# A change to a kernel

A Trainium2 kernel in raw Bass. Each change is traced through the code before it is run; then its result is given, and at the end why.

## The inputs

From the reference program:

~~~python
kernel_name = 'mk_seq_postln_d1_jaxref_r4_b59cee'
_drawn_inputs = setup_inputs
def setup_inputs(seed: int=0):
    np.random.seed(seed)
    _w = jnp.asarray
    def _L0_attn_setup():
        import jax, jax.numpy as jnp
        import numpy as np
        IN_FEATURES = 512
        HEAD_NUM = 64
        D = IN_FEATURES // HEAD_NUM
        SCALE = float(np.sqrt(D))
        key = jax.random.key(seed)
        ks = jax.random.split(key, 9)
        F = IN_FEATURES
        x = jax.random.normal(ks[0], (4, 256, F), dtype=jnp.float32)
        w = lambda k: jax.random.normal(k, (F, F), dtype=jnp.float32) * 0.02
        b = lambda k: jax.random.normal(k, (F,), dtype=jnp.float32) * 0.01
        return {'x': x, 'Wq': w(ks[1]), 'bq': b(ks[2]), 'Wk': w(ks[3]), 'bk': b(ks[4]), 'Wv': w(ks[5]), 'bv': b(ks[6]), 'Wo': w(ks[7]), 'bo': b(ks[8])}
    _L0_attn_in = _L0_attn_setup()
    def _L0_ffn_setup():
        import jax, jax.numpy as jnp
        import numpy as np
        TOPK = 6
        CAP = 256
        ROUTE_SCALE = 1.0
        key = jax.random.key(seed)
        k = jax.random.split(key, 6)
        B, T, C = (2, 512, 512)
        E, H, HS = (64, 64, 128)
        std = 0.01
        return {'x': jax.random.normal(k[0], (B, T, C), jnp.float32), 'w_gate': jax.random.normal(k[1], (C, E), jnp.float32) * std, 'w_shared_up': jax.random.normal(k[2], (C, 2 * HS), jnp.float32) * std, 'w_shared_down': jax.random.normal(k[3], (HS, C), jnp.float32) * std, 'w_up': jax.random.normal(k[4], (E, C, 2 * H), jnp.float32) * std, 'w_down': jax.random.normal(k[5], (E, H, C), jnp.float32) * std}
    _L0_ffn_in = _L0_ffn_setup()
    _d = {'L0_attn_x': _L0_attn_in['x'], 'L0_attn_Wq': _L0_attn_in['Wq'], 'L0_attn_bq': _L0_attn_in['bq'], 'L0_attn_Wk': _L0_attn_in['Wk'], 'L0_attn_bk': _L0_attn_in['bk'], 'L0_attn_Wv': _L0_attn_in['Wv'], 'L0_attn_bv': _L0_attn_in['bv'], 'L0_attn_Wo': _L0_attn_in['Wo'], 'L0_attn_bo': _L0_attn_in['bo'], 'L0_ffn_w_gate': _L0_ffn_in['w_gate'], 'L0_ffn_w_shared_up': _L0_ffn_in['w_shared_up'], 'L0_ffn_w_shared_down': _L0_ffn_in['w_shared_down'], 'L0_ffn_w_up': _L0_ffn_in['w_up'], 'L0_ffn_w_down': _L0_ffn_in['w_down']}
    _x0 = _d['L0_attn_x']
    _d['L0_attn_x'] = jax.random.normal(jax.random.fold_in(jax.random.key(seed), 1), (1, 2048, 512), dtype=_x0.dtype)
    del _x0
    return _d
def setup_inputs(seed=0):
    import zlib
    import numpy as np
    out = dict(_drawn_inputs(seed))
    spreads = {}
    factors = {'L0_attn_Wq': 8.0,
     'L0_attn_bq': 8.0,
     'L0_attn_Wk': 8.0,
     'L0_attn_bk': 8.0,
     'L0_attn_Wv': 7.693,
     'L0_attn_bv': 8.0,
     'L0_attn_Wo': 6.288,
     'L0_attn_bo': 5.907,
     'L0_ffn_w_gate': 8.0,
     'L0_ffn_w_shared_up': 8.0,
     'L0_ffn_w_shared_down': 8.0,
     'L0_ffn_w_up': 8.0,
     'L0_ffn_w_down': 8.0}
    for name, (base, spread) in spreads.items():
        noise = np.random.default_rng([zlib.crc32(name.encode()), seed]).standard_normal(out[name].shape)
        drawn = base * np.exp(spread * noise) if base else spread * noise
        out[name] = jnp.asarray(drawn.astype(out[name].dtype))
    for name, factor in factors.items():
        out[name] = (out[name] * factor).astype(out[name].dtype)
    return out
~~~

## The kernel

This version passes the check below. Parts that the changes do not touch are left out, as marked.

~~~python
from contextlib import ExitStack
import numpy as np
import concourse.bass as bass
from concourse import mybir
F32 = mybir.dt.float32
F32R = mybir.dt.float32r
BF16 = mybir.dt.bfloat16
U32 = mybir.dt.uint32
ALU = mybir.AluOpType
ACT = mybir.ActivationFunctionType
AX = mybir.AxisListType
P = 128
BANK = 512
def ticks():
    now = [0]
    def to(n):
        while now[0] < n:
            now[0] += 1
            yield
# ... lines 20 to 24 left out
def build(nc, x, x_t, Wq, bq, Wk, bk, Wv, bv, Wo, bo, w_gate, w_sup, w_sdown, w_up, w_down, out):
    _, T, C = x.shape
    D = 64
    H = C // D
    SCALE = float(np.sqrt(8.0))
    E = w_gate.shape[2]
# ... lines 31 to 35 left out
    QC = 256
    QT = QC // P
    NCH = T // QC
# ... lines 39 to 45 left out
    with ctx:
        def sb(name, shape, dt=F32, stack=ctx):
            return stack.enter_context(nc.sbuf_tensor(name, shape, dt))
        def sem(name):
            return ctx.enter_context(nc.semaphore(name))
        def hbm(name, shape, dt=F32):
            return nc.dram_tensor(name, shape, dt).ap()
# ... lines 53 to 58 left out
        pv_acc = ctx.enter_context(nc.psum_tensor("pv_acc", [P, BANK], F32))
        misc = ctx.enter_context(nc.psum_tensor("misc", [P, BANK], F32))
        ident = sb("ident", [P, P])
# ... lines 62 to 79 left out
        q_hi.append(sb("q_hi1", [P, 2 * BANK], F32R, early))
        q_lo.append(sb("q_lo1", [P, 2 * BANK], F32R, early))
# ... lines 82 to 87 left out
        before = sb("before", [P, P], BF16, att)
# ... lines 89 to 91 left out
        row_min = sb("row_min", [P, 2, QT, 2], F32, att)
        row_sum = sb("row_sum", [P, 2, QT, 2], F32, att)
        row_total = sb("row_total", [P, QT], F32, att)
# ... lines 95 to 107 left out
        prob = sb("prob", [P, 2, QT, T], F32, att)
        p_hi = [sb(f"p_hi{i}", [P, 4, QC], F32R, att) for i in range(2)]
        p_lo = [sb(f"p_lo{i}", [P, 4, QC], F32R, att) for i in range(2)]
        q_stack = [sb(f"q_stack{i}", [P, 2, QC], F32R, att) for i in range(2)]
        scaled = sb("scaled", [P, QC], F32, att)
        moved = sb("moved", [P, QC], F32, att)
        feats = sb("feats", [P, H // 2, QC], F32, att)
        resid = [sb(f"resid{i}", [P, WITH], F32, att) for i in range(QT)]
# ... lines 116 to 136 left out
        row_inv = sb("row_inv", [P, QT, 2 * D], F32, att)
# ... lines 138 to 147 left out
        rows_behind = [sb(f"rows_behind_{part}", [P, KC, CAP], F32R, behind) for part in ("hi", "lo")]
# ... lines 149 to 152 left out
        up_pairs.append(sb(f"up_pair{NB // 2 - 1}", [P, 2, KC, 2 * HE]))
# ... lines 154 to 166 left out
        NP, ND = 13 + DEFER, 6
        rows_hi.append(sb("rows_hi2", [P, KC, CAP], F32R, moe))
        rows_lo.append(sb("rows_lo2", [P, KC, CAP], F32R, moe))
        up_pairs += [sb(f"up_pair{i}", [P, 2, KC, 2 * HE], F32, moe) for i in range(NB // 2, 11)]
        down_w += [sb(f"down_w{i}", [2 * HE, C], F32, moe) for i in range(NB // 2, ND)]
        up_pairs += [sb(f"up_pair{i}", [P, 2, KC, 2 * HE], F32, moe) for i in range(11, 13)]
        moe.close()
        rows_hi.append(rows_behind[0])
        rows_lo.append(rows_behind[1])
        LATE_ROWS = (0, 1, 3)
        NG, BY_PE = 7, 3
        got = [sb(f"got{i}", [P, TOPK, C]) for i in range(NG)]
        f_stats = hid[0][:, 0:12].rearrange("p (t n) -> p t n", t=2)
        f_mv = hid[0][:, 12:12 + 2 * NT].rearrange("p (t n) -> p t n", n=2)
        f_rstd, f_shift = (hid[0][:, 44 + i * NT:44 + (i + 1) * NT] for i in range(2))
        g_const, g_lo, g_vlo, g_join, g_bias, g_root, g_count = (sem(f"pool_{n}") for n in (
            "const", "p_lo", "v_lo", "join", "bias", "root", "count"))
        g_wlo, g_froot, v_uplo = sem("pool_up_lo"), sem("pool_final_root"), sem("dve_up_lo")
        p_k, p_q, p_v = (sem(f"pe_{n}") for n in ("k", "q", "v"))
        p_scores, p_turned, p_pv, p_spread = (sem(f"pe_{n}") for n in ("scores", "turned", "pv", "spread"))
# ... lines 187 to 193 stand in the diff
            "x_lo", "w_lo", "k_lo", "q_lo", "v_add", "v_lo"))
        v_min, v_lo, v_sum, v_inv, v_scaled, v_feats = (sem(f"dve_{n}") for n in (
            "min", "p_lo", "sum", "inverse", "evacuated", "feats"))
        v_resid, v_norm = sem("dve_resid"), sem("dve_norm")
        v_meas, v_route = [sem(f"dve_measure{j}") for j in range(2)], [sem(f"dve_route{j}") for j in range(2)]
        v_suplo, v_rlo, v_gate, v_hid, v_base = (sem(f"dve_{n}") for n in (
            "sup_lo", "rows_lo", "gate", "hid", "base"))
        v_acc, v_fin, a_out = sem("dve_acc"), sem("dve_final"), sem("act_out")
        a_diag, p_comb, v_rowat, v_code = sem("act_diag"), sem("pe_combined"), sem("dve_row_at"), sem("dve_code")
        d_x = [sem(f"dma_x{i}") for i in range(KC + 3)]
        d_w = [sem(f"dma_w{i}") for i in range(KC + 2)]
        d_bias, d_bv, d_once, d_wo, d_zero, d_sup = (sem(f"dma_{n}") for n in (
            "bias", "bv", "once", "wo", "zero", "sup"))
        d_qst, d_q = [sem(f"dma_q_store{i}") for i in range(2)], [sem(f"dma_q{i}") for i in range(2)]
        d_moved, d_feats, d_st, d_st_late = (sem(f"dma_{n}") for n in ("moved", "feats", "x1_store", "x1_store_late"))
        d_scat = [sem(f"dma_scatter{j}") for j in range(2)]
        d_resid = [sem(f"dma_resid{j}") for j in range(QT)]
        SH = NT // 2 - DEFER
        NI = SH + E
        for d in range(DEFER):
            unused = base[:, 2 * (SH - 1 + d):2 * (SH + d), :].rearrange("p t n -> p (t n)")
            up_pairs.append(unused.rearrange("p (g k h) -> p g k h", g=2, k=KC))
        d_r, d_up = [sem(f"dma_rows{b}") for b in range(NB)], [sem(f"dma_up{b}") for b in range(NP)]
        d_down = [sem(f"dma_down{b}") for b in range(ND)]
        d_yzero, d_fill = sem("dma_y_zero"), sem("dma_zero_block")
        d_y = [sem(f"dma_y{b}") for b in range(NY)]
        d_got = [sem(f"dma_got{i}") for i in range(NG)]
        d_last = [sem(f"dma_got_last{i}") for i in range(3)]
        d_o, v_last = sem("dma_out"), sem("dve_last")
        STEPS, LAG = 4, 6
        LAST = NCH * H * STEPS
# ... lines 225 to 239 left out
        for s in range(LAST + LAG):
            takes += ([("turn", s - LAG)] if s >= LAG else []) + ([("scores", s)] if s < LAST else [])
# ... lines 242 to 252 left out
        def wait_bank(e, take, bank):
# ... lines 254 to 266 left out
            elif kind == "turn" and n % 2:
                e.wait_ge(a_copy, n // 2 + 1)
# ... lines 269 to 315 left out
        AHEAD, K_ROUTE, END = NB - 1, 16, NCH - 1
        P0, P1 = 14, 38
# ... lines 318 to 329 left out
        def attention_over(e):
            e.wait_ge(p_scores, LAST)
            e.wait_ge(p_pv, LAST)
# ... lines 333 to 339 left out
        def head_used(e, h):
            e.wait_ge(p_scores, (END * H + h) * STEPS + STEPS)
# ... lines 342 to 347 left out
        def bank_of(c, j):
            return pv_acc if c == END and j else misc
        def after(n, part):
            return 3 * (n + LEAD) + part
# ... lines 352 to 371 left out
        def load_rows(e, n):
# ... lines 373 to 378 left out
            elif n >= SH:
                rows_free(e, b, n - SH)
                if n < SH + NB:
                    for j in range(2):
                        e.wait_ge(d_scat[j], 16 * TOPK * NCH)
# ... lines 384 to 390 left out
        def load_up(e, pair):
# ... lines 392 to 396 left out
            elif pair >= NB // 2:
                attention_over(e)
                if pair == 10:
                    head_out(e, NCH * H - 1)
                if 11 <= pair < 13:
                    e.wait_ge(p_proj, 2 * NCH)
# ... lines 403 to 406 left out
                if pair == 12:
                    for j in range(2):
                        e.wait_ge(v_route[j], K_ROUTE * NCH)
# ... lines 410 to 414 left out
        def load_down(e, pair):
            b = pair % ND
            if pair < ND:
                attention_over(e)
                if pair >= NB // 2:
                    head_out(e, NCH * H - 1)
# ... lines 421 to 423 left out
        LAST_TILE, BESIDE, PIECES = NT - 1, NT - 4, 3
        FINAL = [range(t, t + 2) for t in range(0, BESIDE, 2)] + [range(t, t + 1) for t in range(BESIDE, NT)]
        part_of = {u: n for n, part in enumerate(FINAL) for u in part}
# ... lines 427 to 441 left out
        def sync(e):
# ... lines 443 to 465 left out
            e.dma_start(zero_hbm.rearrange("p (u n) -> p u n", n=ZW), zeros[:, :].unsqueeze(1).to_broadcast(
# ... lines 467 to 469 left out
            for n in range(8):
                pair, g = divmod(n, 2)
                e.wait_ge(v_qlo, n + 1)
                for part, src in ((0, q_hi[g]), (1, q_lo[g])):
                    e.dma_start(q_hbm[pair, part, :, g * 2 * BANK:(g + 1) * 2 * BANK],
# ... lines 475 to 477 left out
            def load_q(m):
# ... lines 479 to 481 left out
                src = q_hbm[h // 2, :, (h % 2) * D:(h % 2 + 1) * D, c * QC:(c + 1) * QC].rearrange("s c q -> c s q")
                for half in (slice(0, D), slice(D, P)):
# ... lines 484 to 494 left out
            def chunk_end(c):
# ... lines 496 to 498 left out
                yield from to(P1)
                store_x1(2 * c + 1, 1)
                yield from to(P1 + 30)
            def load_resid(c, j):
# ... lines 503 to 507 left out
                e.dma_start(rows_of_chunk(c, j), x_tiles[c * QT + j]).then_inc(d_resid[j], 16)
            def load_for_shared(s):
# ... lines 510 to 512 left out
                elif s == 23:
                    for j in range(QT):
# ... lines 515 to 523 left out
            for s in range(LAST + LAG + 2):
                if s < LAST and s % STEPS == STEPS - 1 and s // STEPS + 2 < NCH * H:
                    load_q(s // STEPS + 2)
                side_step(jobs)
                mv, uv = divmod(s - LAG - 1, STEPS)
                if mv >= 0 and uv == STEPS - 1:
                    e.wait_ge(v_scaled, mv + 1)
                    e.dma_start(moved[0:D, :], scaled[D:P, :]).then_inc(d_moved, 16)
                    if mv % H == H - 1 and mv // H < END:
                        jobs.append(chunk_end(mv // H))
                mj, uj = divmod(s - LAG - 2, STEPS)
                if mj >= 0 and uj == STEPS - 1 and mj % 2:
                    e.wait_ge(g_join, mj + 1)
                    e.dma_start(feats[D:P, (mj % H) // 2, :], moved[0:D, :]).then_inc(d_feats, 16)
# ... lines 538 to 541 left out
                load_for_shared(s - END * H * STEPS)
                if s == STEPS:
                    e.wait_ge(v_vadd, NS)
                    e.dma_start(wo_sb[:, :, :], Wo[:, :, :]).then_inc(d_wo, 16)
                elif 2 * STEPS <= s < 2 * STEPS + E - Z_EARLY:
                    zero_disp(range(Z_EARLY + s - 2 * STEPS, Z_EARLY + s - 2 * STEPS + 1))
# ... lines 548 to 589 left out
        def gpsimd(e):
            e.memset(ident[:, :], 0.0).then_inc(g_const, 1)
            e.wait_ge(g_const, 1)
            e.affine_select(out=ident[:, :], in_=ident[:, :], compare_op=ALU.not_equal, fill=1.0, base=0,
# ... lines 594 to 605 left out
            for g in range(NS):
                e.wait_ge(a_vhi, 2 * g + 2)
                src = v_plain[g % 2][:, 0, :].rearrange("p (h c) -> p h c", h=H)
                e.tensor_tensor(v_pair[:, 2 * g, :, D:P], src, v_pair[:, 2 * g, :, 0:D].bitcast(F32),
# ... lines 610 to 624 left out
                    e.wait_ge(v_code, 2 * c + j + 1)
                e.indirect_dma_start(
                    disp_hbm, bass.IndirectOffsetOnAxis(scat[j][:, k:k + 1], 0), sent_of_chunk(c, j), None,
                    bounds_check=E * CAP - 1, oob_is_err=False).then_inc(d_scat[j], 16)
            def chunk_end(c):
                to = ticks()
                yield from to(10)
                root(c, 0)
                yield from to(P0 + 1)
                root(c, 1)
                yield from to(P0 + 15)
                count(c, 0)
                yield from to(P1)
                e.wait_ge(v_route[0], K_ROUTE * c + 12)
                if c == 0:
                    e.wait_ge(d_zero, 16 * E)
                scatter(c, 0, 0)
                scatter(c, 0, 1)
                yield from to(P1 + 2)
                scatter(c, 0, 2)
                scatter(c, 0, 3)
# ... lines 646 to 652 stand in the diff
                    if k == 0:
                        e.wait_ge(v_route[1], K_ROUTE * c + 12)
                    scatter(c, 1, k)
                    scatter(c, 1, k + 1)
            def last_end(c):
                to = ticks()
                yield from to(after(-1, 1))
                root(c, 0)
                root(c, 1)
                yield from to(after(0, 0))
                count(c, 0)
                for j in range(2):
                    yield from to(after(0, 1 + j))
                    e.wait_ge(v_route[j], K_ROUTE * c + 12)
                    for k in range(TOPK):
                        scatter(c, j, k)
            jobs = []
            for s in range(LAST + LAG + 2):
                r = s - LAG
                if 0 <= r < LAST and r % 2:
                    m, u = divmod(r, STEPS)
                    e.wait_ge(a_copy, r // 2 + 1)
                    e.tensor_tensor(p_lo[1][:, 2:4, :], prob[:, m % 2, :, (4 * u + 2) * P:(4 * u + 4) * P],
                                    p_hi[1][:, 2:4, :].bitcast(F32), ALU.subtract).then_inc(g_lo, 1)
                side_step(jobs)
                mv, uv = divmod(s - LAG - 1, STEPS)
                if mv >= 0 and uv == STEPS - 1 and mv % H == H - 1 and mv // H < END:
                    jobs.append(chunk_end(mv // H))
# ... lines 681 to 684 left out
                if s - END * H * STEPS in (31, 33):
                    bias_resid(END, (s - END * H * STEPS - 31) // 2)
                mj, uj = divmod(s - LAG - 2, STEPS)
                if mj >= 0 and uj == STEPS - 1:
# ... lines 689 to 691 left out
                    target = moved[0:D, :] if mj % 2 else feats[0:D, (mj % H) // 2, :]
                    e.tensor_tensor(target, scaled[0:D, :], moved[0:D, :], ALU.add).then_inc(g_join, 1)
# ... lines 694 to 720 left out
            for n, part in enumerate(FINAL):
                tiles = slice(part.start, part.stop)
                if LAST_TILE in part:
# ... lines 724 to 727 left out
                e.tensor_tensor(f_rstd[:, tiles], f_mv[:, tiles, 1], half_neg[:, :].to_broadcast([P, len(part)]),
# ... lines 729 to 731 left out
        def scalar(e):
            def split_weights(i):
# ... lines 734 to 737 left out
                e.activation(w_hi[m % 2][:, ks, :], w_raw[m][:, ks, :], ACT.Copy).then_inc(a_whi, 1)
            def split_x(i):
                g, ks = x_piece(i)
                e.wait_ge(d_x[i], 16)
                e.activation(x_hi[:, 4 * g:4 * g + 4, ks, :].rearrange("p t k q -> p k t q"),
                             x_raw[g][:, ks, :].rearrange("p k (t q) -> p k t q", t=4), ACT.Copy).then_inc(a_xhi, 1)
# ... lines 744 to 748 left out
            for n in range(8):
# ... lines 750 to 753 left out
                for odd in range(2):
                    hi = slice(odd * D, (odd + 1) * D)
# ... lines 756 to 770 left out
            for g in range(NS):
# ... lines 772 to 775 left out
                for t in range(2):
                    e.activation(v_pair[:, 2 * g + t, :, 0:D],
                                 v_plain[g % 2][:, t, :].rearrange("p (h c) -> p h c", h=H),
                                 ACT.Copy).then_inc(a_vhi, 1)
            constants_in(e)
            def flip_x1(c, j):
# ... lines 782 to 786 left out
                e.activation(routing_of(c, j).x1_t[:, :, :], bank_of(c, j)[:, :].rearrange("p (k q) -> p k q", k=KC),
                             ACT.Copy).then_inc(a_x1t, 1)
# ... lines 789 to 792 left out
            def chunk_end(c):
# ... lines 794 to 798 left out
                yield from to(P1 + 2)
                flip_x1(c, 1)
                yield from to(P1 + 4)
                raise_score(c, 1)
                yield from to(P1 + 30)
            def last_end(c):
                to = ticks()
                yield from to(after(-1, 2))
                flip_x1(c, 0)
                raise_score(c, 0)
                yield from to(after(0, 1))
                flip_x1(c, 1)
                yield from to(after(0, 2))
                raise_score(c, 1)
            jobs = []
            for s in range(LAST + LAG + 2):
                r = s - LAG
                m, u = divmod(r, STEPS)
                if 0 <= r < LAST:
# ... lines 818 to 820 left out
                        e.wait_ge(p_pv, r - 1)
                    for half in range(2):
                        two = slice(2 * half, 2 * half + 2)
                        e.wait_ge(p_turned, 2 * r + half + 1)
                        e.activation(p_hi[b][:, two, :], view[:, two, :], ACT.Copy).then_inc(a_phi, 1)
                    if u % 2:
                        e.activation(prob[:, m % 2, :, (4 * u + 2) * P:(4 * u + 4) * P], view[:, 2:4, :],
                                     ACT.Copy).then_inc(a_copy, 1)
                side_step(jobs)
                mv, uv = divmod(s - LAG - 1, STEPS)
                if mv >= 0 and uv == STEPS - 1 and mv % H == H - 1 and mv // H < END:
                    jobs.append(chunk_end(mv // H))
                if s == LAST + 4:
                    e.wait_ge(d_sup, 32)
                    head_used(e, H - 1)
                    e.activation(sup_hi[:, :, :], sup_w[:, :, :], ACT.Copy).then_inc(a_suphi, 1)
                if 3 <= s < LAST + 3:
                    me, ue = divmod(s - 3, STEPS)
                    half, j = divmod(ue, QT)
                    e.wait_ge(v_min, 4 * me + 2 + j + 1)
                    keys = prob[:, me % 2, j, half * HALF:(half + 1) * HALF]
# ... lines 842 to 847 stand in the diff
                for f in flips_at(n):
                    e.wait_ge(p_flip, f + 1)
                    if f >= LEAD:
                        e.wait_ge(p_up, f - LEAD + 1)
                    e.activation(rows_hi[f % LEAD][:, :, :],
                                 slot_of_take("flip", f)[:, :].rearrange("p (k q) -> p k q", k=KC),
                                 ACT.Copy).then_inc(a_rhi, 1)
                for g in split_at(n):
                    e.wait_ge(d_up[g // 2 % NP], 16 * (g // 2 // NP + 1))
                    if g >= NU:
                        e.wait_ge(p_up, SH + g - NU + 1)
                    e.activation(up_hi[g % NU][:, :, :], up_w(g), ACT.Copy).then_inc(a_uphi, 1)
                side_step(jobs)
                i = n + 1
                if 0 <= i < NI:
                    o = i % 2
                    width, gate = up_parts(i)[:2]
                    e.wait_ge(p_up, i + 1)
                    if i >= 2:
                        e.wait_ge(v_hid, i - 1)
                    if i < SH:
# ... lines 869 to 872 left out
                for i in outputs_at(n):
                    e.wait_ge(p_down, y_pair(i))
                    y_free(e, i)
                    e.activation(y_out[i % NY][:, :, :],
                                 slot_of_take("down", i)[:, :].rearrange("p (t n) -> p t n", t=2),
                                 ACT.Copy).then_inc(a_y, 1)
                side_step(jobs)
            for d in range(DEFER):
                e.wait_ge(p_flip, NI + d + 1)
                e.wait_ge(p_up, NI)
                e.activation(rows_hi[LATE_ROWS[d]][:, :, :],
                             slot_of_take("flip", NI + d)[:, :].rearrange("p (k q) -> p k q", k=KC),
                             ACT.Copy).then_inc(a_rhi, 1)
# ... lines 886 to 890 left out
            def make_diag(u):
                if u >= 2:
                    e.wait_ge(p_comb, u - 1)
                for i, k in enumerate(by_pe(u)):
                    e.activation(diag(u, i), ident[:, :], ACT.Copy, scale=weight_of[:, u, k:k + 1]).then_inc(a_diag, 1)
# ... lines 896 to 916 left out
        def up_parts(n):
# ... lines 918 to 921 left out
            bank = (pv_acc, misc)[odd]
            return HE, bank[0:HE, 0:CAP], bank[HE:2 * HE, 0:CAP], hid[pair % 2][odd * HE:(odd + 1) * HE, :]
        def vector(e):
# ... lines 925 to 942 left out
            for n in range(8):
                g, pair = divmod(n, H // 2)
                tok = slice(g * 2 * BANK, (g + 1) * 2 * BANK)
                for odd in range(2):
                    h, hi, lo = 2 * pair + odd, slice(odd * D, (odd + 1) * D), slice((1 - odd) * D, (2 - odd) * D)
# ... lines 948 to 963 left out
            def add_v(g):
# ... lines 965 to 968 left out
                e.tensor_tensor(v_plain[g % 2][:, :, :],
                                slot_of_take("v", g)[:, :].rearrange("p (t n) -> p t n", t=2),
                                bv_all.unsqueeze(1).to_broadcast([P, 2, C]), ALU.add).then_inc(v_vadd, 1)
            def low_v(g):
                e.wait_ge(a_vhi, 2 * g + 2)
                e.tensor_tensor(v_pair[:, 2 * g + 1, :, D:P],
                                v_plain[g % 2][:, 1, :].rearrange("p (h c) -> p h c", h=H),
                                v_pair[:, 2 * g + 1, :, 0:D].bitcast(F32), ALU.subtract).then_inc(v_vlo, 1)
# ... lines 977 to 998 left out
            def score_experts(c, j):
# ... lines 1000 to 1003 left out
                e.reciprocal(own.score[:, :], own.score[:, :]).then_inc(done, 1)
            def choose(c, j):
# ... lines 1006 to 1012 left out
            def mark(c, j):
# ... lines 1014 to 1016 left out
                e.tensor_tensor(
                    own.onehot[:, :, :], iota_e[:, :].unsqueeze(1).to_broadcast([P, TOPK, E]),
                    own.top_f[:, :].unsqueeze(2).to_broadcast([P, TOPK, E]), ALU.is_equal).then_inc(done, 1)
            def mark_any(c, j):
# ... lines 1021 to 1026 left out
            def write_codes(c, j):
# ... lines 1028 to 1030 left out
            def pick_rank(c, j):
                own, done = routing_of(c, j), v_route[j]
                e.wait_ge(p_rank, 2 * c + j + 1)
                e.tensor_tensor(own.onehot[:, :, :], own.onehot[:, :, :],
                                bank_of(c, j)[:, 0:E].unsqueeze(1).to_broadcast([P, TOPK, E]),
                                ALU.mult).then_inc(done, 1)
            def find_place(c, j):
# ... lines 1038 to 1040 left out
            def find_slots(c, j):
                own, done, at = routing_of(c, j), v_route[j], K_ROUTE * c
                e.wait_ge(done, at + 9)
                e.tensor_scalar(own.over[:, :], own.place[:, :], float(CAP), float(SKIP), ALU.is_ge,
                                ALU.mult).then_inc(done, 1)
                e.scalar_tensor_tensor(out=own.slot_f[:, :], in0=own.top_f[:, :], scalar=float(CAP),
                                       in1=own.place[:, :], op0=ALU.mult, op1=ALU.add).then_inc(done, 1)
                e.wait_ge(done, at + 11)
                e.wait_ge(d_scat[j], 16 * TOPK * c)
                e.tensor_tensor(scat[j][:, :], own.slot_f[:, :], own.over[:, :], ALU.add).then_inc(done, 1)
            def sum_top(c, j):
                own, done, at = routing_of(c, j), v_route[j], K_ROUTE * c
                e.tensor_reduce(own.top_sum[:, :], own.top[:, 0:TOPK], AX.X, ALU.add).then_inc(done, 1)
                e.wait_ge(done, at + 13)
                e.reciprocal(own.top_sum[:, :], own.top_sum[:, :]).then_inc(done, 1)
            def share(c, j):
                own, done, at = routing_of(c, j), v_route[j], K_ROUTE * c
                e.wait_ge(done, at + 14)
                e.tensor_scalar(own.top[:, 0:TOPK], own.top[:, 0:TOPK], own.top_sum[:, 0:1], None,
                                ALU.mult).then_inc(done, 1)
            def keep_weights(c, j):
                own = routing_of(c, j)
                e.wait_ge(v_route[j], K_ROUTE * c + 15)
# ... lines 1064 to 1079 stand in the diff
                yield from to(after(-1, 0))
                weigh(NCH * H // 2 - 1)
                yield from to(after(-1, 1))
                add_resid(c, 0)
                measure(c, 0)
                normalize(c, 0)
                add_resid(c, 1)
                measure(c, 1)
                for j, choice, slots in ((0, after(-1, 2), after(-1, 2)), (1, after(0, 1), after(0, 2))):
                    yield from to(choice)
                    if j == 0:
                        normalize(c, 1)
                    for part in (score_experts, choose, mark, mark_any, write_codes):
                        part(c, j)
                    yield from to(slots)
                    for part in (pick_rank, find_place, find_slots):
                        part(c, j)
                yield from to(after(1, 1))
                for j in range(2):
                    for part in (sum_top, share, keep_weights):
                        part(c, j)
            def chunk_end(c):
# ... lines 1102 to 1113 left out
                yield from to(P1)
                normalize(c, 1)
                yield from to(P1 + 4)
                keep_weights(c, 0)
                yield from route(c, 1, to, P1)
                yield from to(P1 + 28)
                keep_weights(c, 1)
                yield from to(P1 + 30)
            jobs = []
            for s in range(LAST + LAG + 2):
                side_step(jobs)
                r = s - LAG
                m, u = divmod(r, STEPS)
                if 0 <= r < LAST:
                    b = u % 2
                    view = slot_of_take("turn", r)[:, :].rearrange("p (t q) -> p t q", t=4)
                    for half in range(2 - u % 2):
                        two = slice(2 * half, 2 * half + 2)
                        e.wait_ge(a_phi, 2 * r + half + 1)
                        e.tensor_tensor(p_lo[b][:, two, :], view[:, two, :], p_hi[b][:, two, :].bitcast(F32),
                                        ALU.subtract).then_inc(v_lo, 1)
                mv, uv = divmod(s - LAG - 1, STEPS)
                if mv >= 0 and uv == STEPS - 1:
                    e.wait_ge(p_pv, 4 * mv + 4)
                    if mv:
                        head_out(e, mv - 1)
                    e.tensor_copy(scaled[:, :], pv_acc[:, 0:QC]).then_inc(v_scaled, 1)
                    if mv % H == H - 1 and mv // H < END:
                        jobs.append(chunk_end(mv // H))
                if r >= 10 and r % 8 == 3:
                    weigh(r // 8 - 1)
                if s == LAST + 5:
                    e.wait_ge(a_suphi, 1)
                    e.tensor_tensor(sup_lo[:, :, :], sup_w[:, :, :], sup_hi[:, :, :].bitcast(F32),
                                    ALU.subtract).then_inc(v_suplo, 1)
                if s < LAST:
                    ms, us = divmod(s, STEPS)
                    half, j = divmod(us, QT)
                    e.wait_ge(p_scores, s + 1)
                    if ms >= 2:
                        e.wait_ge(p_turned, 2 * ((ms - 2) * 4 + 2 * half + 1) + 2)
                        e.wait_ge(g_lo, ((ms - 2) * 4 + 2 * half + 1) // 2 + 1)
                    if half:
                        e.wait_ge(v_min, s - 1)
                    first = row_min[:, ms % 2, j, 0:1] if half else 3.0e38
                    e.tensor_scalar(
                        prob[:, ms % 2, j, half * HALF:(half + 1) * HALF], slot_of_take("scores", s)[:, :],
                        -1.0 / SCALE, first, ALU.mult, ALU.min,
                        accum_out=row_min[:, ms % 2, j, half:half + 1]).then_inc(v_min, 1)
                if s < V_LATE:
                    low_v(NS - V_LATE - 1 + s)
# ... lines 1165 to 1181 stand in the diff
                e.wait_ge(p_down, n + 1)
                e.tensor_tensor(base[:, 2 * group:2 * group + 2, :],
                                slot_of_take("down", n)[:, :].rearrange("p (t n) -> p t n", t=2),
                                rows[rows_of_item(n)][:, :, 0:C], ALU.add).then_inc(v_base, 1)
            attention_over(e)
            jobs = [last_end(END)]
            for n in range(-LEAD, NI + 1):
                for f in flips_at(n):
                    e.wait_ge(a_rhi, f + 1)
                    e.tensor_tensor(rows_lo[f % LEAD][:, :, :],
                                    slot_of_take("flip", f)[:, :].rearrange("p (k q) -> p k q", k=KC),
                                    rows_hi[f % LEAD][:, :, :].bitcast(F32), ALU.subtract).then_inc(v_rlo, 1)
                    if f < SH or (f - SH) % 2 == 0:
                        continue
                    pair, b = (f - SH) // 2, rows_of_item(f - 1)
                    e.tensor_tensor(hit[pair % 2][:, :, :, :], rows_all[:, b:b + 2, :, C:WITH].bitcast(U32),
                                    code_of[:, 2 * pair:2 * pair + 2].unsqueeze(2).unsqueeze(3).to_broadcast(
                                        [P, 2, 2, TOPK]), ALU.bitwise_xor).then_inc(v_rowat, 1)
                    e.wait_ge(v_rowat, 2 * pair + 1)
                    e.tensor_reduce(row_at[:, 4 * pair:4 * pair + 4],
                                    hit[pair % 2][:, :, :, :].rearrange("p i t k -> p (i t) k"), AX.X,
# ... lines 1203 to 1256 left out
            for n, part in enumerate(FINAL):
                tiles, done = slice(part.start, part.stop), measured(n) - 2
                for u in part:
# ... lines 1260 to 1267 left out
                for u in part:
                    measure_out(u, done - 2 * (part.stop - u))
                e.wait_ge(v_fin, done)
                e.tensor_scalar(f_mv[:, tiles, 1], f_mv[:, tiles, 1], EPS, None, ALU.add).then_inc(v_fin, 1)
                if LAST_TILE in part:
# ... lines 1273 to 1277 left out
        def tensor(e):
            def three_products(dst, weights, moving, done=None, first=lambda k: None):
                for k in range(KC):
                    first(k)
                    for n, (a, b) in enumerate(((0, 0), (0, 1), (1, 0))):
                        made = e.matmul(dst, weights[a](k), moving[b](k), start=(k, n) == (0, 0),
                                        stop=(k, n) == (KC - 1, 2))
                if done is not None:
                    made.then_inc(done, 1)
# ... lines 1287 to 1320 left out
            misc_read, late_read = [], [(v_scaled, NCH * H)]
            def reads_of(c, j):
                return late_read if c == END and j else misc_read
            def wait_misc(reads=misc_read):
                if reads:
                    e.wait_ge(*reads[-1])
            def out_project(c, j):
                e.wait_ge(d_wo, 16)
                e.wait_ge(v_feats, (c + 1) * H // 2)
                wait_misc(reads_of(c, j))
                for k in range(KC):
                    made = e.matmul(bank_of(c, j)[:, :], feats[:, k, j * P:(j + 1) * P], wo_sb[:, k, :],
                                    start=k == 0, stop=k == KC - 1)
                made.then_inc(p_proj, 1)
                reads_of(c, j).append((v_resid, 2 * c + j + 1))
            def turn_x1(c, j):
                e.wait_ge(v_norm, 2 * c + j + 1)
                wait_misc(reads_of(c, j))
                for k in range(KC):
                    made = e.transpose(bank_of(c, j)[:, k * P:(k + 1) * P], rows_of_chunk(c, j)[:, k * P:(k + 1) * P],
                                       ident[:, :])
                made.then_inc(p_x1t, 1)
                reads_of(c, j).append((a_x1t, 2 * c + j + 1))
            def gate_scores(c, j):
                wait_misc(reads_of(c, j))
                for k in range(KC):
                    made = e.matmul(bank_of(c, j)[:, 0:E], routing_of(c, j).x1_t[:, k, :], wg_sb[:, k, :],
                                    start=k == 0, stop=k == KC - 1)
                made.then_inc(p_gate, 1)
                reads_of(c, j).append((a_score, 2 * c + j + 1))
            def rank(c, j):
                bank = bank_of(c, j)
                e.wait_ge(v_route[j], K_ROUTE * c + 7)
                e.wait_ge(g_count, 2 * c + j)
                wait_misc(reads_of(c, j))
                e.matmul(bank[:, 0:E], before[:, :], routing_of(c, j).picked[:, :], start=True, stop=False)
# ... lines 1357 to 1372 stand in the diff
                turn_x1(c, 0)
                yield from to(after(0, 0))
                gate_scores(c, 0)
                yield from to(after(0, 1))
                turn_x1(c, 1)
                rank(c, 0)
                yield from to(after(0, 2))
                gate_scores(c, 1)
                yield from to(after(1, 1))
                rank(c, 1)
            def chunk_end(c):
                to = ticks()
                yield from to(7)
                out_project(c, 0)
                yield from to(11)
                out_project(c, 1)
                for j, start in ((0, P0), (1, P1)):
                    yield from to(start + 1)
# ... lines 1391 to 1397 stand in the diff
            for s in range(LAST + LAG + 2):
                r = s - LAG
                m, u = divmod(r, STEPS)
                if 0 <= r < LAST:
                    view = slot_of_take("turn", r)[:, :].rearrange("p (t q) -> p t q", t=4)
                    wait_bank(e, ("turn", r), 0)
                    wait_bank(e, ("turn", r), 1)
                    e.wait_ge(a_exp, 4 * m + 2 * (u // 2) + 2)
                    for t in range(4):
                        for j in range(QT):
                            made = e.transpose(view[:, t, j * P:(j + 1) * P],
                                               prob[:, m % 2, j, (4 * u + t) * P:(4 * u + t + 1) * P], ident[:, :])
                        if t % 2:
                            made.then_inc(p_turned, 1)
                if s < LAST:
                    ms, us = divmod(s, STEPS)
                    half, j = divmod(us, QT)
                    slot, qs = slot_of_take("scores", s), q_stack[ms % 2]
                    e.wait_ge(d_q[ms % 2], 32 * (ms // 2 + 1))
                    for n in range(2):
                        wait_bank(e, ("scores", s), n)
                        keys = slice(half * HALF + n * BANK, half * HALF + (n + 1) * BANK)
                        for part in range(2):
                            made = e.matmul(slot[:, n * BANK:(n + 1) * BANK], qs[:, part, j * P:(j + 1) * P],
                                            k_stack[:, ms % H, keys], start=part == 0, stop=part == 1)
# ... lines 1423 to 1430 stand in the diff
                if rv >= 0 and rv < LAST:
                    b = uv % 2
                    if rv == 0:
                        e.wait_ge(a_vhi, 2 * NS)
                        e.wait_ge(v_vlo, NS)
                        e.wait_ge(g_vlo, NS)
                    if uv == 0 and mv:
                        e.wait_ge(v_scaled, mv)
                    for t in range(4):
                        if t % 2 == 0:
                            e.wait_ge(a_phi, 2 * rv + t // 2 + 1)
                            if uv % 2 and t == 2:
                                e.wait_ge(g_lo, rv // 2 + 1)
                            else:
                                e.wait_ge(v_lo, lo_count(rv, t // 2))
                        kt = 4 * uv + t
                        for part, src in enumerate((p_hi[b], p_lo[b])):
                            made = e.matmul(pv_acc[:, 0:QC], v_pair[:, kt, mv % H, :], src[:, t, :],
                                            start=kt == 0 and part == 0, stop=kt == NT - 1 and part == 1)
                    made.then_inc(p_pv, 1)
# ... lines 1451 to 1456 stand in the diff
                    e.wait_ge(v_norm, NT)
                else:
                    rows_in(e, f)
                wait_bank(e, ("flip", f), 0)
                wait_bank(e, ("flip", f), 1)
                for k in range(KC):
                    for t in range(2):
                        made = e.transpose(view[:, k, t, :], rows[rows_of_item(f)][:, t, k * P:(k + 1) * P], ident[:, :])
                made.then_inc(p_flip, 1)
            def rows_split(b):
                return [lambda k: rows_hi[b][:, k, :], lambda k: rows_lo[b][:, k, :]]
            def shared_up(i, b):
                e.wait_ge(v_rlo, i + 1)
                e.wait_ge(v_suplo, 1)
                wait_bank(e, ("up", i), 0)
                wait_bank(e, ("up", i), 1)
                for half in range(2):
                    cols = slice(half * HS, (half + 1) * HS)
                    three_products(slot_of_take("up", i)[:, half * CAP:(half + 1) * CAP],
                                   [lambda k: sup_hi[:, k, cols], lambda k: sup_lo[:, k, cols]], rows_split(b),
                                   p_up if half else None)
            def expert_up(i):
# ... lines 1479 to 1481 left out
                else:
                    wait_misc((late_read, misc_read)[(i - SH) % 2])
                low_made(e, i - SH)
                w = (i - SH) % NU
                three_products((pv_acc, misc)[(i - SH) % 2][:, 0:CAP],
                               [lambda k: up_hi[w][:, k, :], lambda k: up_lo[w][:, k, :]], rows_split(i % LEAD), p_up)
            def shared_down(n):
# ... lines 1489 to 1492 left out
                for t in range(2):
                    made = e.matmul(slot[:, t * BANK:(t + 1) * BANK], hid[n % 2][:, t * P:(t + 1) * P],
                                    sdown_w[:, :], start=True, stop=True)
                made.then_inc(p_down, 1)
            def expert_down(items):
# ... lines 1498 to 1503 left out
                for t in range(2):
                    for i in items:
                        at = slice((i - SH) % 2 * HE, ((i - SH) % 2 + 1) * HE)
                        made = e.matmul(slot_of_take("down", i)[:, t * BANK:(t + 1) * BANK],
                                        hid[pair % 2][at, t * P:(t + 1) * P], down_w[pair % ND][at, :],
                                        start=True, stop=True)
                        if t:
                            made.then_inc(p_down, 1)
# ... lines 1512 to 1536 left out
            for u in range(NT):
                if u >= 6:
                    e.wait_ge(v_acc, acc_before(u - 6) + 1)
                if u < BESIDE:
                    e.matmul(comb(u), ident[:, :], base[:, u, :], start=True, stop=False)
                for i, k in enumerate(by_pe(u)):
                    got_in(e, u, k)
                    e.wait_ge(a_diag, diag_before(u) + i + 1)
                    made = e.matmul(comb(u), diag(u, i), got[u % NG][:, k, :], start=i == 0 and u >= BESIDE,
                                    stop=k == by_pe(u)[-1])
                made.then_inc(p_comb, 1)
# ... lines 1548 to 1559 left out
def kernel(**inputs):
# ... lines 1561 to 1566 left out
    def pass_in(name, a):
        a = np.ascontiguousarray(a)
        arrays[name] = a
        args.append(nc.dram_tensor(name, a.shape, mybir.dt.from_np(a.dtype), kind="ExternalInput").ap())
# ... lines 1571 to 1581 left out
    for i, (shape, dtype) in enumerate(_OUTS):
        dt = mybir.dt.from_np(np.dtype(dtype))
        args.append(nc.dram_tensor(f"out_{i}", shape, dt, kind="ExternalOutput").ap())
# ... lines 1585 to 1587 left out
~~~

## The check

Each version is built for the chip and then run in the instruction-level simulator with its race detector on. The run must end, and the outputs must be finite and agree with the reference within bounds. A version can fail by a data race, a semaphore race, a deadlock, NaN or inf, wrong values, a read of memory that it has not written, or a refusal by the build. The simulator fills memory that was never written with NaN and refuses most reads of bytes that still belong to an earlier tile.

## Change 1, to the kernel above

~~~diff
--- before.py
+++ after.py
@@ -187,7 +187,7 @@
         p_proj, p_x1t, p_gate, p_rank = (sem(f"pe_{n}") for n in ("proj", "x1_turned", "gate", "rank"))
         p_flip, p_up, p_down = (sem(f"pe_{n}") for n in ("rows_turned", "up", "down"))
         a_xhi, a_whi, a_khi, a_qhi, a_vhi = (sem(f"act_{n}") for n in ("x_hi", "w_hi", "k_hi", "q_hi", "v_hi"))
-        a_exp, a_phi, a_copy = (sem(f"act_{n}") for n in ("exp", "p_hi", "p_copy"))
+        a_exp, a_phi, a_copy, a_inv, a_spread = (sem(f"act_{n}") for n in ("exp", "p_hi", "p_copy", "inverse", "spread"))
         a_x1t, a_score = sem("act_x1_turned"), sem("act_score")
         a_suphi, a_rhi, a_uphi, a_gate, a_y = (sem(f"act_{n}") for n in ("sup_hi", "rows_hi", "up_hi", "gate", "y"))
         v_xlo, v_wlo, v_klo, v_qlo, v_vadd, v_vlo = (sem(f"dve_{n}") for n in (
@@ -646,7 +646,7 @@
                 yield from to(P1 + 4)
                 scatter(c, 0, 4)
                 scatter(c, 0, 5)
-                yield from to(P1 + 17)
+                yield from to(P1 + 15)
                 count(c, 1)
                 for k in range(0, TOPK, 2):
                     yield from to(P1 + (20 if c < END - 1 else 48) + k)
@@ -842,6 +842,16 @@
                     e.activation(keys, keys, ACT.Exp, bias=row_min[:, me % 2, j, 1:2], scale=-1.0,
                                  accum_out=row_sum[:, me % 2, j, half:half + 1]).then_inc(a_exp, 1)
                 side_step(jobs)
+                if 0 <= r < LAST and u == 3 - m % 2:
+                    e.wait_ge(v_inv, m + 1)
+                    if m >= 2 and m % 2 == 0:
+                        e.wait_ge(v_feats, m // 2)
+                    e.activation(row_inv[:, :, m % 2 * D:(m % 2 + 1) * D],
+                                 row_total[:, :].unsqueeze(2).to_broadcast([P, QT, D]), ACT.Copy).then_inc(a_inv, 1)
+                if 0 <= r < LAST and u == 3 and m % 2:
+                    e.wait_ge(p_spread, m // 2 + 1)
+                    e.activation(row_inv[:, :, :].rearrange("p j q -> p (j q)"), misc[:, 0:QC],
+                                 ACT.Copy).then_inc(a_spread, 1)
             attention_over(e)
             jobs = [last_end(END)]
             for n in range(-LEAD, NI + 1):
@@ -1064,16 +1074,15 @@
                 e.scalar_tensor_tensor(out=weight_of[:, 2 * c + j, :], in0=own.place[:, :], scalar=float(CAP),
                                        in1=own.top[:, 0:TOPK], op0=ALU.is_lt, op1=ALU.mult).then_inc(v_route[j], 1)
             def route(c, j, clock, start):
-                for tick, part in ((6, score_experts), (8, choose), (10, mark), (12, mark_any), (15 + 2 * j, pick_rank),
-                                   (16 + 2 * j, write_codes), (17 + 2 * j, find_place), (19 + 2 * j, find_slots),
-                                   (21 + 2 * j, sum_top), (23 + 2 * j, share)):
+                for tick, part in ((6, score_experts), (8, choose), (10, mark), (12, mark_any), (15, pick_rank),
+                                   (16, write_codes), (17, find_place), (19, find_slots), (21, sum_top), (23, share)):
                     yield from clock(start + tick)
                     part(c, j)
             def weigh(pair):
                 e.wait_ge(g_join, 2 * pair + 2)
                 e.wait_ge(d_feats, 16 * (pair + 1))
-                e.wait_ge(p_spread, pair + 1)
-                e.tensor_tensor(feats[:, pair % (H // 2), :], feats[:, pair % (H // 2), :], misc[:, 0:QC],
+                e.wait_ge(a_spread, pair + 1)
+                e.tensor_tensor(feats[:, pair % (H // 2), :], feats[:, pair % (H // 2), :], row_inv[:, :, :].rearrange("p j q -> p (j q)"),
                                 ALU.mult).then_inc(v_feats, 1)
             def last_end(c):
                 to = ticks()
@@ -1165,17 +1174,14 @@
                     add_v(NS - V_LATE + s)
                 elif s == V_LATE + 1:
                     low_v(NS - 1)
-                if 0 <= r < LAST and u == 2:
+                if 0 <= r < LAST and u == 1:
                     e.wait_ge(a_exp, 4 * m + 4)
                     if m:
-                        e.wait_ge(v_inv, m)
+                        e.wait_ge(a_inv, m)
                     e.tensor_tensor(row_total[:, :], row_sum[:, m % 2, :, 0], row_sum[:, m % 2, :, 1],
                                     ALU.add).then_inc(v_sum, 1)
                     e.wait_ge(v_sum, m + 1)
-                    if m >= 2:
-                        e.wait_ge(p_spread, m // 2)
-                    e.reciprocal(row_inv[:, :, m % 2 * D:(m % 2 + 1) * D],
-                                 row_total[:, :].unsqueeze(2).to_broadcast([P, QT, D])).then_inc(v_inv, 1)
+                    e.reciprocal(row_total[:, :], row_total[:, :]).then_inc(v_inv, 1)
                 side_step(jobs)
             def add_base(n):
                 group = group_of(n)
@@ -1357,16 +1363,14 @@
                 e.matmul(bank[:, 0:E], ones_bf[:, :], count_so_far[:, :], start=False, stop=True).then_inc(p_rank, 1)
                 reads_of(c, j).append((v_route[j], K_ROUTE * c + 8))
             def spread(pair):
-                e.wait_ge(v_inv, 2 * pair + 2)
+                e.wait_ge(a_inv, 2 * pair + 2)
                 wait_misc()
                 for j in range(QT):
                     made = e.transpose(misc[:, j * P:(j + 1) * P], row_inv[:, j, :], ident[:, :])
                 made.then_inc(p_spread, 1)
-                misc_read.append((v_feats, pair + 1))
+                misc_read.append((a_spread, pair + 1))
             def last_end(c):
                 to = ticks()
-                yield from to(after(-1, 0))
-                spread(NCH * H // 2 - 1)
                 yield from to(after(-1, 1))
                 out_project(c, 0)
                 out_project(c, 1)
@@ -1391,7 +1395,7 @@
                     turn_x1(c, j)
                     yield from to(start + 3)
                     gate_scores(c, j)
-                    yield from to(start + 14 + 2 * j)
+                    yield from to(start + 14)
                     rank(c, j)
                 yield from to(P1 + 30)
             jobs = []
@@ -1423,8 +1427,6 @@
                     made.then_inc(p_scores, 1)
                     if s < V_LATE:
                         make_v(NS - V_LATE + s)
-                if r >= 10 and r % 8 == 2:
-                    spread(r // 8 - 1)
                 side_step(jobs)
                 rv = s - LAG - 1
                 mv, uv = divmod(rv, STEPS)
@@ -1451,6 +1453,8 @@
                     if uv == STEPS - 1 and mv % H == H - 1 and mv // H < END:
                         jobs.append(chunk_end(mv // H))
                 side_step(jobs)
+                if 0 <= r < LAST and u == 3 and m % 2:
+                    spread(m // 2)
             def flip(f):
                 view = slot_of_take("flip", f)[:, :].rearrange("p (k t q) -> p k t q", k=KC, t=2)
                 if f == SH - 1:
~~~

### Trace

1. Hunks in order.
   - Semaphores: `a_inv` and `a_spread` are added.
   - gpsimd `chunk_end`: `count(c, 1)` moves from tick P1+17 to P1+15.
   - scalar loop: two ACT copies are added, `row_total` broadcast into a half of `row_inv`, then `misc[:, 0:QC]` into all of `row_inv`.
   - vector `route`: the `2 * j` offsets go.
   - `weigh`: it waits `a_spread` and multiplies by `row_inv` instead of `misc`.
   - vector loop: the sum moves from u == 2 to u == 1, and the reciprocal is in place on `row_total`.
   - tensor `spread`: it waits `a_inv`, and its registered reader is `a_spread`. The call in `last_end` goes.
   - tensor `chunk_end`: `rank` loses its `2 * j`.
   - tensor loop: `spread` moves from r % 8 == 2 to the end of the step with u == 3 and m odd.

2. Constants. H = 512/64 = 8, NCH = 8, STEPS = 4, LAST = 256, LAG = 6, so there are 64 heads and 32 pairs. With r = s - 6, head m covers r = 4m..4m+3.

3. `row_total`, first trips. For m=0, vector at r=1 (s=7) waits `a_exp` 4. Scalar issues exps for `me, ue = divmod(s - 3, STEPS)`, so head 0 ends at s=6. That is earlier than s=7, so the earlier tick u == 1 is satisfiable. The add increments `v_sum`, `e.wait_ge(v_sum, m + 1)` follows, and the in-place reciprocal increments `v_inv`. The same-engine read-after-write is therefore covered. Scalar at r=3 waits `v_inv` 1, writes half 0 and increments `a_inv` to 1. For m=1, vector at r=5 waits `a_inv` 1 before overwriting `row_total`. Scalar writes half 1 at r=6 (u == 2) after `v_inv` 2, making `a_inv` 2. That wait also orders the new add behind the previous reciprocal.

4. `row_inv`, pair 0. At the end of r=7 tensor runs `spread(0)`: `a_inv` >= 2, two transposes into `misc`, `p_spread` 1. Scalar at the end of r=7 waits `p_spread` 1, so both transposes have read `row_inv` before the copy overwrites it. `a_spread` becomes 1. Vector `weigh(0)` at r=11 waits `a_spread` 1. Could head 2's half overwrite the spread values first? Scalar at r=11 has `if m >= 2 and m % 2 == 0: e.wait_ge(v_feats, m // 2)`, which is `v_feats` 1, given by `weigh(0)`. Head 3's half comes later on the same queue. No overwrite precedes the read.

5. Does the r=11 wait close a cycle? Vector at r=11 needs `a_phi` up to 23 before `weigh`, and scalar issues those at the start of r=11, before its new wait. `weigh(0)` also needs `g_join` 2 and `d_feats` 16, issued by gpsimd and sync at r=9. Vector's next `a_inv` 3 wait is at r=13. No cycle.

6. Middle trip with jobs. After chunk c, put r0 = 32c+32. Tensor, vector and scalar append the job between two `side_step` calls. If each call advances a job once (`side_step` is left out), code after an odd tick T runs at r0+(T+1)/2 in the first call, and after an even T at r0+T/2 in the second.
   - Tensor: `out_project` at +4 and +6, `turn_x1(0)` +8, `gate_scores(0)` +9, `rank(0)` +14, `turn_x1(1)` +20, `gate_scores(1)` +21, `rank(1)` +26.
   - Spreads: the ends of +7, +15, +23 and +31.

7. Can scalar's `p_spread` wait deadlock because `spread` waits a reader of `misc` that comes later?
   - +15: the last reader is `pick_rank(c, 0)`, tick P0+15 = 29, vector +15 first call. It is ahead of vector's +15 body and needs nothing from scalar's blocked tail.
   - +23: the reader is `raise_score(c, 1)`, tick 42, scalar +21, already issued.
   - +31: the reader is `pick_rank(c, 1)`, new tick 53, vector +27.
   - +7: the reader is `add_resid(c, 1)` through `v_resid` 2c+2. Its tick is in omitted lines. Vector first needs the blocked scalar in the body of +8, for `a_phi`, so `add_resid` must come by tick 15. `out_project(c, 1)` is at 11, and `turn_x1(c, 0)` at 15 already waits for the same reader. The printed lines show no cycle, though the exact tick is not visible.

8. The `j` offsets. `rank(c, 1)` at tick 52 waits `v_route[1]` +7, from `mark_any` at tick 50, and `g_count` 2c+1, from `count(c, 0)` at gpsimd tick 29. `pick_rank` at 53 follows `rank` at 52, the same spacing as j=0 (28, 29). `count(c, 1)` at 53 has the spacing of `count(c, 0)` at 29. `find_slots` at 57 precedes the scatters from 58. `K_ROUTE * c + 8` still names `pick_rank`, because the call order is unchanged.

9. Out-projection. `out_project(c, 0)` at r0+4 needs `v_feats` 4(c+1). `weigh(4c+3)` is issued at r = 8(4c+4)+3 = r0+3. Satisfied.

10. `misc` as a PSUM bank. Could ACT's read meet a TensorE write? `misc_read.append((a_spread, pair + 1))` makes the next user of `misc` wait until the copy is complete, and `p_spread` orders the copy after the transposes. Vector no longer reads `misc` in `weigh`. The Trainium skill's PSUM page makes any two engines on one bank and quadrant a collision; here every handover has a semaphore. `pv_acc` is another tensor and another bank.

11. Last trip. Head 63 is odd: vector at r=253, scalar half 1 at r=254 with `a_inv` 64, `spread(31)` at the end of r=255, scalar copy making `a_spread` 32. `weigh(31)` in vector's `last_end` waits 32. The loops run to r=257, so nothing is skipped, and removing the call in tensor's `last_end` prevents a double spread. `out_project(END, 0)` waits `v_feats` 32 and `a_spread` 32.

12. Reused memory after attention. `row_total` is now last read by scalar. Reuse waits `p_pv` 256; tensor issues that PV product at r=256, after `spread(31)` passed its wait on `a_inv` 64, so the read is complete. `row_inv` now lives until `weigh(31)`. It is allocated after `feats` in `att`; pairs 11 and 12, late in `moe`, wait `p_proj` 16, which follows `v_feats` 32. Exact overlays, and that of `rows_behind`, rest on omitted lines; no printed line shows a load over `row_inv` without that guard.

13. Operands. ACT reads SBUF [P, 2, 64] with a step-0 broadcast and writes 128 values; it reads 256 fp32 of PSUM and writes 256 to SBUF. `weigh` has two SBUF inputs, both starting at partition 0, the same quadrant. The values are fp32 copies of the same reciprocals, transposed in the same layout, so numbers do not change. No buffer is added.

14. Weighing. The riskiest new access is ACT reusing `row_inv` for both the untransposed and the spread values. It is closed by `e.wait_ge(p_spread, m // 2 + 1)` on one side and `e.wait_ge(v_feats, m // 2)` on the other. The residual risks are the unseen tick of `add_resid(c, 1)` and the unseen overlay. No fault appears in the printed lines, so the forecast is a pass.

Verdict before the run: it passes the check (chance of passing: 86 in 100).

### Result

The version passed the check.

## Why change 1 passed

A near version failed with a data race:

~~~text
PsumBankConflict: PSUM bank conflict (core 0): DVE READ(pv_acc) and the earlier PE WRITE(pv_acc) both use PSUM bank 6, partitions 0-31, and nothing orders them: the earlier instruction is PE instruction #774 and engine DVE is only synchronized with PE instructions through #772.
Prior Instruction I-11100 :  PE Matmult out=[dt.float32@pv_acc_set+384:[[512, 128], [1, 128]]] in=[dt.float32@ident_set:[[128, 128], [1, 128]], dt.float32@row_inv_set+128:[[256, 128], [1, 128]]] start_tensor_calc=True stop_tensor_calc=True is_transpose=True tile_size=(128, 128) tile_position=(0, 0)  update:S[pe_spread]++1
[cut]
~~~

From that version to this one (the hunks that bear on the fault; 2 others are left out):

~~~diff
--- before.py
+++ after.py
@@ -843,10 +843,14 @@
                                  accum_out=row_sum[:, me % 2, j, half:half + 1]).then_inc(a_exp, 1)
                 side_step(jobs)
-                if 0 <= r < LAST and u == 3:
+                if 0 <= r < LAST and u == 3 - m % 2:
                     e.wait_ge(v_inv, m + 1)
-                    if m >= 2:
-                        e.wait_ge(p_spread, m // 2)
+                    if m >= 2 and m % 2 == 0:
+                        e.wait_ge(v_feats, m // 2)
                     e.activation(row_inv[:, :, m % 2 * D:(m % 2 + 1) * D],
                                  row_total[:, :].unsqueeze(2).to_broadcast([P, QT, D]), ACT.Copy).then_inc(a_inv, 1)
+                if 0 <= r < LAST and u == 3 and m % 2:
+                    e.wait_ge(p_spread, m // 2 + 1)
+                    e.activation(row_inv[:, :, :].rearrange("p j q -> p (j q)"), misc[:, 0:QC],
+                                 ACT.Copy).then_inc(a_spread, 1)
             attention_over(e)
             jobs = [last_end(END)]
@@ -1078,6 +1082,6 @@
                 e.wait_ge(g_join, 2 * pair + 2)
                 e.wait_ge(d_feats, 16 * (pair + 1))
-                e.wait_ge(p_spread, pair + 1)
-                e.tensor_tensor(feats[:, pair % (H // 2), :], feats[:, pair % (H // 2), :], pv_acc[:, QC:2 * QC],
+                e.wait_ge(a_spread, pair + 1)
+                e.tensor_tensor(feats[:, pair % (H // 2), :], feats[:, pair % (H // 2), :], row_inv[:, :, :].rearrange("p j q -> p (j q)"),
                                 ALU.mult).then_inc(v_feats, 1)
             def last_end(c):
@@ -1361,9 +1365,9 @@
             def spread(pair):
                 e.wait_ge(a_inv, 2 * pair + 2)
-                if pair:
-                    e.wait_ge(v_feats, pair)
+                wait_misc()
                 for j in range(QT):
-                    made = e.transpose(pv_acc[:, QC + j * P:QC + (j + 1) * P], row_inv[:, j, :], ident[:, :])
+                    made = e.transpose(misc[:, j * P:(j + 1) * P], row_inv[:, j, :], ident[:, :])
                 made.then_inc(p_spread, 1)
+                misc_read.append((a_spread, pair + 1))
             def last_end(c):
                 to = ticks()
@@ -1447,9 +1451,9 @@
                                             start=kt == 0 and part == 0, stop=kt == NT - 1 and part == 1)
                     made.then_inc(p_pv, 1)
-                    if uv == STEPS - 1 and mv % 2:
-                        spread(mv // 2)
                     if uv == STEPS - 1 and mv % H == H - 1 and mv // H < END:
                         jobs.append(chunk_end(mv // H))
                 side_step(jobs)
+                if 0 <= r < LAST and u == 3 and m % 2:
+                    spread(m // 2)
             def flip(f):
                 view = slot_of_take("flip", f)[:, :].rearrange("p (k t q) -> p k t q", k=KC, t=2)
~~~

It holds because the spread weights leave PSUM through a counted hand-over. `spread` now transposes into `misc` after `wait_misc()` and registers `misc_read.append((a_spread, pair + 1))`, so the next user of `misc` that calls `wait_misc` waits for ACT's copy. `weigh` then reads `row_inv` in SBUF after `e.wait_ge(a_spread, pair + 1)`. The easiest place to break is `row_inv`, which holds both forms: `e.wait_ge(p_spread, m // 2 + 1)` keeps the copy behind the transposes, and `e.wait_ge(v_feats, m // 2)` keeps the next even head's half behind `weigh`.

The near version put the transposes in `pv_acc[:, QC + j * P:QC + (j + 1) * P]`. The message names PE #774, the `pe_spread` transpose at `pv_acc_set+384`, against a DVE read of `pv_acc` ordered only through PE #772. That reader is likely `e.tensor_copy(scaled[:, :], pv_acc[:, 0:QC])`, whose `p_pv` wait does not cover the `spread` issued just after the last product. The columns are disjoint but the bank is shared. The rule, from the message and the PSUM page, is that two engines on one bank and quadrant need an order. In the passing version `spread` leaves `pv_acc` alone.

The trace in hindsight. The forecast was right. Steps 4 and 10 decided it: the counted reuse of `row_inv`, and the ordered hand-over of `misc`. In step 7, the last entry before the `spread` at +23 is from `gate_scores(c, 1)`, `(a_score, 2 * c + j + 1)`, and `raise_score(c, 1)` stands at P1 + 4 = 42, which gives scalar +21, as the step says. Steps 6 and 7 rested on the left-out `side_step` and on the unseen tick of `add_resid(c, 1)`, step 12 on unseen overlays. The pass settles these for the simulator only; on a chip, not run.

To carry over. When a result moves into a PSUM bank that another engine reads, check the order by bank and not by column; when a copy out to SBUF replaces the direct read, check that the bank's next writer waits for the copy and that the SBUF buffer's next writer waits for its last reader.
